# A change to a kernel

A Trainium2 kernel in raw Bass. Each change is traced through the code before it is run; then its result is given, and at the end why.

## The inputs

From the reference program:

~~~python
kernel_name = 'mk_gnn_resnorm_d2_gnn_r8_538fb1'
~~~

The reference program's inputs, by name, type and shape:

~~~text
x: float32 [6250, 64]
src: int32 [206250]
dst: int32 [206250]
edge_attr_64: float32 [206250, 64]
L0_gnn_W: float32 [128, 256]
L0_gnn_att: float32 [1, 4, 128]
L0_gnn_bias: float32 [64]
L0_gnn_bn_gamma: float32 [4]
L0_gnn_bn_beta: float32 [4]
L1_gnn_W1: float32 [64, 64]
L1_gnn_b1: float32 [64]
L1_gnn_W2: float32 [64, 64]
L1_gnn_b2: float32 [64]
~~~

## The kernel

This version passes the check below. Parts that the changes do not touch are left out, as marked.

~~~python
import concourse.bass as bass
from concourse import mybir
from contextlib import ExitStack
fp32 = mybir.dt.float32
bf16 = mybir.dt.bfloat16
i32 = mybir.dt.int32
ALU = mybir.AluOpType
ACT = mybir.ActivationFunctionType
AX = mybir.AxisListType
P = 128
D = 64
H = 4
C = H * D
K = 8
UT = 2
BU = 6
PRE = 3
# ... lines 18 to 27 left out
LANE = C + D + 1
RW = DOT + DOTS
# ... lines 30 to 77 left out
def rounds(eng, n, emit, start=0):
# ... lines 79 to 94 left out
        def two(i, first=first, h=h):
# ... lines 96 to 100 left out
def before(i, j, depth, width):
    return (j - depth, i + 1) if j >= depth else (j - depth + width, i)
# ... lines 103 to 110 left out
def gnn_kernel(nc, x, src, dst, ea, W, att, bias, gamma, beta, W1, b1, W2, b2, out):
# ... lines 112 to 119 left out
    def sb(ctx, name, shape, dt, side=None):
        return ctx.enter_context(nc.sbuf_tensor(own(name), shape, dt, side=side))
    def ps(ctx, name, shape, dt):
        return ctx.enter_context(nc.psum_tensor(own(name), shape, dt))
    def sem(ctx, name):
        if ctx not in stages:
            stages[ctx] = []
            ctx.callback(give_back, ctx)
        stages[ctx].append(nc.alloc_semaphore(own(name)))
        return stages[ctx][-1]
# ... lines 130 to 132 left out
    with top:
# ... lines 134 to 143 left out
        m["io128"] = sb(top, "io128", [P, P], fp32)
        m["io128b"] = sb(top, "io128b", [P, P], bf16)
# ... lines 146 to 151 left out
        m["W2d"] = sb(top, "W2d", [P, C], fp32)
# ... lines 153 to 176 left out
        with ExitStack() as edge:
            m["sums"] = sb(edge, "sums_lanes", [P, H + 1, z.TT], fp32)
# ... lines 179 to 189 left out
            m["parts0"] = sb(top, "parts0", [P, NB, PARTS, D], bf16, side="right")
# ... lines 191 to 195 left out
            m["early"] = [sb(top, f"adj_early{j}", [P, NB, P], bf16, side="right") for j in range(EARLY)]
# ... lines 197 to 208 left out
def key_stage(nc, z, m, sb, ps, sem, x, src, dst):
    NB, HB, NG, T = z.NB, z.HB, z.NG, z.NG * K
    with ExitStack() as ctx:
# ... lines 212 to 300 left out
        def _(eng):
# ... lines 302 to 306 left out
            with nc.allow_non_contiguous_dma(reason="one number of each row"):
# ... lines 308 to 347 left out
        def _(eng):
# ... lines 349 to 354 left out
            eng.iota(m["io128"][:, :], [[1, P]], base=0, channel_multiplier=0,
                     allow_small_or_imprecise_dtypes=True).then_inc(made, 1)
            eng.iota(m["io128b"][:, :], [[1, P]], base=0, channel_multiplier=0,
# ... lines 358 to 370 left out
            eng.memset(blank[:, :, LANE:LANE + 1], 1.0).then_inc(blanked, 1)
# ... lines 372 to 385 left out
        def _(eng):
            eng.wait_ge(made, 9)
            c = Count()
            eng.tensor_scalar(m["ident"][:, :], m["io128"][:, :], m["pidx"][:, 0:1], None,
                              ALU.is_equal).then_inc(v, c.up() and 1)
            eng.tensor_scalar(m["identb"][:, :], m["io128"][:, :], m["pidx"][:, 0:1], None,
                              ALU.is_equal).then_inc(v, c.up() and 1)
            eng.tensor_scalar(m["tri"][:, :], m["io128"][:, :], m["pidx"][:, 0:1], None,
# ... lines 394 to 404 left out
            eng.tensor_scalar(lean[:, :], m["io128"][:, 0:HB], -1.0, 0.5, ALU.mult, ALU.add).then_inc(leaning, 1)
# ... lines 406 to 415 left out
            eng.tensor_scalar(from8[:, :], m["io128"][:, 0:REL], base8[:, 0:1], 1.0, ALU.add,
# ... lines 417 to 528 left out
            for h in range(2):
                eng.tensor_scalar(gone[:, h, :], uni[0:1, h, :], 0.0, None, ALU.is_equal).then_inc(v, c.up() and 1)
                eng.tensor_scalar(spare[:, h, :], m["io128"][0:1, 0:HB], float(z.NUH[h] + 1), None,
# ... lines 532 to 570 left out
def tally_stage(nc, z, m, sb, ps, sem):
    HB, NG = z.HB, z.NG
    with ExitStack() as ctx:
# ... lines 574 to 627 left out
        def _(eng):
            def counts(i, first=False, last=False):
                for j in range(2):
                    eng.wait_ge(oh_ready[j], i + 1)
                    eng.matmul(psc[:, 0:K * HB], m["onesb"][:, :], oh[j][:, :], start=(first and j == 0),
                               stop=(last and j == 1), skip_group_check=True).then_inc(oh_used[j], 1)
# ... lines 634 to 639 left out
def spread_stage(nc, z, m, sb, ps, sem, ea, att):
# ... lines 641 to 643 left out
    with ExitStack() as ctx:
# ... lines 645 to 649 left out
        eaT = [sb(ctx, f"eaT{j}", [P, K // 2, P], fp32) for j in range(2)]
# ... lines 651 to 653 left out
        lg = [sb(ctx, f"lgS{h}", [P, 2, 2 * C], fp32) for h in range(2)]
# ... lines 655 to 664 left out
        pre = [ps(ctx, f"preS{h}", [P, 2, 2 * C], fp32) for h in range(2)]
# ... lines 666 to 807 left out
        def _(eng):
# ... lines 809 to 824 left out
            def rank(b, s, h, between):
# ... lines 826 to 842 left out
                with nc.allow_low_precision(reason="one whole number under 2**24 in each sum"):
                    eng.tensor_reduce(idx[s][:, :], ranks[:, :, :], AX.X, ALU.add).then_inc(idx_ready, 1)
            def columns(b, s, q):
# ... lines 846 to 848 left out
                o, c = before(t, q, 2, GQ)
# ... lines 850 to 854 left out
            def lanes(b, s, q):
                r = q % 2
                shape = [P, GT, P // WIDE, WIDE]
                eng.tensor_tensor(one_s[r][:, :, :].rearrange("p k (a w) -> p k a w", w=WIDE),
                                  m["io128b"][:, None, :].rearrange("p k (a w) -> p k a w", w=WIDE).to_broadcast(shape),
                                  pair[q][:, :, 0, None, :].to_broadcast(shape), ALU.is_equal).then_inc(cols_made[q], 1)
            def adj(b, s, q):
                columns(b, s, q)
                lanes(b, s, q)
# ... lines 864 to 885 left out
            def body(b, s, h=1):
                nxt = later(b, s, 1)
                def between(k):
                    if dense(b):
                        (columns, lanes)[k](b, s, 1)
# ... lines 891 to 905 left out
                if dense(nxt[0]):
                    lanes(*nxt, 0)
# ... lines 908 to 921 left out
        def _(eng):
# ... lines 923 to 934 left out
            def softplus(b, s, h):
# ... lines 936 to 938 left out
                eng.activation(lg[h][:, :, :], pre[h][:, :, :], ACT.Exp,
                               accum_out=m["exps"][:, span(2 * t + h, 1)]).then_inc(exp_done[h], 1)
                eng.wait_ge(exp_done[h], t + 1)
                eng.activation(rows[s][:, 4 * h:4 * h + 4, 0:C].rearrange("p (a q) c -> p q a c", q=2),
                               lg[h][:, :, :].rearrange("p q (a c) -> p q a c", c=C), ACT.Ln,
                               bias=1.0).then_inc(out_ready[h], 1)
            def evacuate(b, s):
# ... lines 946 to 948 left out
                eng.activation(eaT[s % 2][:, :, :], turned[:, :, :], ACT.Copy).then_inc(evacuated, 1)
# ... lines 950 to 970 left out
            def one(b, u):
                for s in range(NR_BUF):
                    body(b, s, u)
            def two(i):
                for u in range(2):
                    one(2 * i + u, u)
# ... lines 977 to 979 left out
            if NB % 2:
                one(NB - 1, 0)
# ... lines 982 to 985 left out
        def _(eng):
# ... lines 987 to 995 left out
            def count(b, s):
# ... lines 997 to 1000 left out
                eng.matmul(psr[:, 0:(K + 1) * HB], m["tri"][:, :], oh[j][:, :, :].rearrange("p k h -> p (k h)"),
                           start=True, stop=False, skip_group_check=True)
                for d in range(1, K + 1):
                    mm = eng.matmul(psr[:, d * HB:(K + 1) * HB], m["onesb"][:, :],
                                    oh[j][:, 0:K + 1 - d, :].rearrange("p k h -> p (k h)"),
                                    start=False, stop=(d == K), skip_group_check=True)
                mm.then_inc(ranked, 1)
            def product(b, s, h):
# ... lines 1009 to 1012 left out
                for a in range(2):
                    for q in range(2):
                        eng.matmul(pre[h][:, q, a * C:(a + 1) * C], eaT[j][q * D:(q + 1) * D, 2 * h + a, :],
                                   m["W2d"][q * D:(q + 1) * D, :], start=(a == 0), stop=False, skip_group_check=True)
                eng.wait_ge(ohT_made, t + 1)
                eng.wait_ge(win_in[j], (turns(b, s) + 1) * 16)
                for a in range(2):
                    for q in range(2):
                        mm = eng.matmul(pre[h][:, q, a * C:(a + 1) * C], ohT[j][0:PW, :, 4 * h + 2 * a + q],
                                        win[j][0:PW, :], start=False, stop=True, skip_group_check=True)
                mm.then_inc(pre_ready[h], 1)
            def degrees(b, u):
# ... lines 1025 to 1027 left out
                for c in range(0, NB, DEG):
                    n = min(DEG, NB - c)
                    mm = eng.matmul(turned[:, 0:n, :], m["onesb"][:, :],
                                    cnts[u][:, c:c + n, :, :].rearrange("p c g d -> p c (g d)"),
                                    start=(c == 0), stop=(c + n == NB), skip_group_check=True)
                mm.then_inc(deg_ready, 1)
            def adj(b, s, q):
                t = step(b, s)
                r = q % 2
                o, c = before(t, q, 2, GQ)
# ... lines 1038 to 1061 left out
            def one(b, u):
                for s in range(NR_BUF):
                    body(b, s, u)
            def two(i):
                for u in range(2):
                    one(2 * i + u, u)
# ... lines 1068 to 1071 left out
            if NB % 2:
                one(NB - 1, 0)
            after(eng, body)
def sort_stage(nc, z, m, sb, ps, sem):
    HB, NG, T = z.HB, z.NG, z.NG * K
    n_sort = NG // 2
    with ExitStack() as ctx:
# ... lines 1079 to 1123 left out
        def _(eng):
            steps = 6
            def hots(i, j):
# ... lines 1127 to 1132 left out
                eng.tensor_tensor(
                    ohlo[j][:, :, :], m["io128b"][:, None, :].to_broadcast([P, K, P]),
# ... lines 1135 to 1171 left out
        def _(eng):
            def products(i):
                for j in range(2):
                    eng.wait_ge(oh_ready[j], (i + 1) * 2)
                    wait(eng, summed[j], i)
                    eng.matmul(psr[j][:, 0:(K + 1) * HB], m["tri"][:, :],
                               oh[j][:, :, :].rearrange("p k h -> p (k h)"), start=True, stop=False,
                               skip_group_check=True)
                    for d in range(1, K + 1):
                        mm = eng.matmul(psr[j][:, d * HB:(K + 1) * HB], m["onesb"][:, :],
                                        oh[j][:, 0:K + 1 - d, :].rearrange("p k h -> p (k h)"),
                                        start=False, stop=(d == K), skip_group_check=True)
                    mm.then_inc(ranked[j], 1)
                    for k in range(K):
                        mm = eng.matmul(psd[:, 0:HB], ohlo[j][:, k, :], oh[j][:, k, :], start=False,
                                        stop=False, skip_group_check=True)
                    mm.then_inc(oh_used[j], 1)
            eng.wait_ge(cleared, 2)
            eng.matmul(psd[:, 0:HB], m["onesb"][:, :], oh[0][:, K, :], start=True, stop=False, skip_group_check=True)
            rounds(eng, n_sort, products)
            eng.matmul(psd[:, 0:HB], m["onesb"][:, :], oh[0][:, K, :], start=False, stop=True,
                       skip_group_check=True).then_inc(deg_ready, 1)
def chunk_transform(nc, z, ctx, sb, ps, sem, m, name, source, w_sb, w_dma, cols, finish, each=None, set_up=None):
# ... lines 1195 to 1199 left out
    per = 512 // cols
# ... lines 1201 to 1266 left out
def table_stage(nc, z, m, sb, ps, sem, W):
# ... lines 1268 to 1271 left out
    with ExitStack() as ctx:
# ... lines 1273 to 1296 left out
        def _(eng):
            for j in range(2):
                eng.dma_start(Wsb[j * D:(j + 1) * D, :], W[0:D, :]).then_inc(w_in, 16)
            for j in range(2):
                eng.dma_start(m["W2d"][j * D:(j + 1) * D, :], W[D:2 * D, :]).then_inc(half_in, 16)
# ... lines 1302 to 1314 left out
        def _(eng):
            eng.memset(fill[:, :, :], 0.0).then_inc(zeroed, 1)
            eng.memset(blank[:, :], 0.0).then_inc(zeroed, 1)
            eng.wait_ge(zeroed, 2)
            eng.memset(fill[:, :, LANE:LANE + 1], 1.0).then_inc(zeroed, 1)
            eng.wait_ge(zeroed, 3)
            for b in range(HB):
                fill_last(eng, z, m, rows, fill, 0, b, filled)
            eng.wait_ge(filled, 16 * HB)
        @block.tensor
        def _(eng):
            def turn(p):
                wait(eng, xT_ready, p - NT + 1)
                eng.transpose(psT[p % NT][0:width(p) * D, 0:P],
                              m["xn"][:, 2 * p:2 * p + width(p), :].rearrange("p b d -> p (b d)"), m["ident"][:, :])\
                   .then_inc(turned, 1)
            eng.wait_ge(w_in, 32)
            for p in range(NT):
                turn(p)
            for p in range(NP):
                eng.wait_ge(xT_ready, p + 1)
                wait(eng, rest1, p - NW + 1)
                for j in range(width(p)):
                    mm = eng.matmul(psW[p % NW][:, j, 0:C], xT[p % NT][j * D:(j + 1) * D, :],
                                    Wsb[j * D:(j + 1) * D, :], start=True, stop=True)
                mm.then_inc(times, 1)
                if p + NT < NP:
                    turn(p + NT)
        @block.scalar
        def _(eng):
            def keep_turned(p):
                eng.wait_ge(turned, p + 1)
                wait(eng, times, p - NT + 1)
                w = width(p) * D
                eng.activation(xT[p % NT][0:w, :], psT[p % NT][0:w, 0:P], ACT.Copy).then_inc(xT_ready, 1)
            def cast_hi(p):
                if p % PER == 0:
                    c = p // PER
                    wait(eng, spilled[c % NBITS], c // NBITS * 16)
                eng.wait_ge(times, p + 1)
                eng.activation(own(p, 0), psW[p % NW][:, 0:width(p), 0:C], ACT.Copy).then_inc(hi, 1)
            def cast_mid(p):
                eng.wait_ge(rest1, p + 1)
                eng.activation(own(p, 1), left(p), ACT.Copy).then_inc(mid, 1)
            for s in range(NP + 2):
                if s < NP:
                    keep_turned(s)
                if 0 <= s - 1 < NP:
                    cast_hi(s - 1)
                if 0 <= s - 2 < NP:
                    cast_mid(s - 2)
        @block.vector
        def _(eng):
            def subtract_hi(p):
                eng.wait_ge(hi, p + 1)
                wait(eng, lo, p - NR + 1)
                eng.tensor_tensor(left(p), psW[p % NW][:, 0:width(p), 0:C], own(p, 0), ALU.subtract).then_inc(rest1, 1)
            def subtract_mid(p):
                eng.wait_ge(mid, p + 1)
                eng.tensor_tensor(left(p), left(p), own(p, 1), ALU.subtract).then_inc(rest2, 1)
                eng.wait_ge(rest2, p + 1)
                eng.tensor_copy(own(p, 2), left(p)).then_inc(lo, 1)
            for s in range(NP + 1):
                if s < NP:
                    subtract_hi(s)
                if s >= 1:
                    subtract_mid(s - 1)
def half_stage(nc, z, m, sb, ps, sem, att):
    HB, NU = z.HB, z.NU
    n_it = NU // BU
    with ExitStack() as ctx:
        P3 = sb(ctx, "P3h", [P, HB, PARTS, C], bf16)
        buf = [sb(ctx, f"bufh{j}", [P, UT, 2, C], fp32) for j in range(BU)]
        side = [sb(ctx, f"side{j}", [P, UT, RW - C], fp32) for j in range(BU)]
        one = [sb(ctx, f"one{q}", [P, UT, P], bf16) for q in range(PRE)]
        eaC = [sb(ctx, f"eaC{q}", [P, UT, D], fp32) for q in range(2)]
        eaT = [sb(ctx, f"eaTh{q}", [P, P], fp32) for q in range(2)]
        oneT = [sb(ctx, f"oneT{q}", [P, UT * P], bf16) for q in range(2)]
        lg = [sb(ctx, f"lg{q}", [P, UT, C], fp32) for q in range(PRE)]
        attb = sb(ctx, "attb", [P, 2, H, D], fp32)
        junk = [sb(ctx, f"junk{q}", [P, UT * H, 2, D], bf16) for q in range(2)]
        sums = sb(ctx, "sums", [P, BU * UT * H], fp32)
# ... lines 1397 to 1403 stand in the diff
            sp_read = (sems(s) for s in (
# ... lines 1405 to 1410 stand in the diff
        begun_sums = sem(ctx, "sums_begun")
        block = ctx.enter_context(nc.Block())
        rows = [r.rearrange("(u p k) c -> u p k c", p=P, k=UT) for r in m["rows"]]
        def tiles(i, j, h):
            h = int(i >= z.its[0]) if isinstance(i, int) else h
            return rows[h][span((i - h * z.its[0]) * BU + j, 1)].rearrange("o p k c -> (o p) k c")
        def last(i):
            return isinstance(i, int) and i == n_it - 1
        @block.sync
        def _(eng):
            eng.dma_start(P3[:, :, :, :].rearrange("p b n c -> p b (n c)"),
                          m["ptab"].rearrange("(b p n) c -> p b (n c)", p=P, n=PARTS)).then_inc(parts_in, 16)
            for n in range(2):
                eng.dma_start(attb[:, 1 - n, :, :], att[:, :, n * D:(n + 1) * D].to_broadcast([P, H, D]))\
                   .then_inc(att_in, 16)
            def load_side(i, j, h):
                wait(eng, ea_kept[j], i)
                wait(eng, one_ready[j], i)
                eng.dma_start(side[j][:, :, :], tiles(i, j, h)[:, :, C:RW]).then_inc(side_in[j], 16)
            def load_out(i, j, h):
                wait(eng, sp_read[j], i)
                eng.dma_start(buf[j][:, :, 0, DOTS * D:C], tiles(i, j, h)[:, :, DOTS * D:C]).then_inc(out_in[j], 16)
            def body(i, h):
                for j in range(BU):
                    load_out(i, j, h)
                    if not (last(i) and j + AHEAD >= BU):
                        load_side(*seg(i, j + AHEAD, BU), h)
            for j in range(AHEAD):
                load_side(0, j, 0)
            paired_parts(eng, z.its, body)
        @block.gpsimd
        def _(eng):
            def body(i, h):
                for j in range(BU):
                    o, c = before(i, j, PRE, BU)
                    eng.wait_ge(side_in[j], (i + 1) * 16)
                    wait(eng, o_turned[o], c)
                    eng.sem_inc(keeping, 1)
                    eng.tensor_scalar(one[j % PRE][:, 1, :], m["io128b"][:, :], side[j][:, 1, LANE - C:LANE - C + 1], 0.0,
                                      ALU.add, ALU.is_equal).then_inc(second_ready[j], 1)
                    eng.tensor_copy(m["sums"][:, 0:1 + DOTS, span((i * BU + j) * UT, UT)],
                                    side[j][:, :, LANE - C:RW - C].rearrange("p k n -> p n k"))\
                       .then_inc(begun_sums, 1)
                    o, c = before(i, j, 2, BU)
                    wait(eng, x_turned[o], c)
                    eng.sem_inc(keeping, 1)
                    eng.tensor_copy(eaC[j % 2][:, :, :], side[j][:, :, 0:D]).then_inc(ea_kept[j], 1)
            paired_parts(eng, z.its, body)
        @block.vector
        def _(eng):
            def places(i, j):
                q = j % PRE
# ... lines 1463 to 1469 stand in the diff
                o, c = before(i, j, 2, BU)
                eng.wait_ge(out_in[j], (i + 1) * 16)
                eng.wait_ge(sp_ready[j], i + 1)
                wait(eng, sp_read[o], c)
                if j == 0:
                    wait(eng, kept, i)
                for k in range(UT):
                    for h in range(H):
                        n = (j * UT + k) * H + h
# ... lines 1479 to 1490 stand in the diff
                for j in range(BU):
                    if not (last(i) and j + PRE >= BU):
                        places(*seg(i, j + PRE, BU))
                    finish(i, j)
                eng.wait_ge(sp_read[BU - 1], i + 1)
                w = BU * UT
                made = sums[:, :].rearrange("p (t h) -> p h t", h=H)
                eng.tensor_copy(m["alpha"][:, DOTS:H, span(i * w, w)], made[:, DOTS:H, :])
                eng.wait_ge(begun_sums, (i + 1) * BU)
# ... lines 1500 to 1505 stand in the diff
        @block.scalar
        def _(eng):
            def evacuate(i, j):
                q = j % 2
                o, c = before(i, j, 2, BU)
                wait(eng, pre_ready[o], c)
                eng.wait_ge(x_turned[j], i + 1)
                eng.activation(eaT[q][:, :], psx[q], ACT.Copy).then_inc(x_evac[j], 1)
                eng.activation(oneT[q][:, :], pso[q], ACT.Copy).then_inc(o_evac[j], 1)
            def softplus(i, j):
                q = j % PRE
# ... lines 1517 to 1523 stand in the diff
                eng.activation(buf[j][:, :, 1, 0:C], lg[q][:, :, :], ACT.Ln, bias=1.0).then_inc(sp_ready[j], 1)
            def body(i, h):
                for j in range(BU):
                    if not (last(i) and j + 2 >= BU):
                        evacuate(*seg(i, j + 2, BU))
                    if not (last(i) and j + 1 >= BU):
                        softplus(*seg(i, j + 1, BU))
            eng.preload_act_table_set("natural_log_exp_and_others")
            evacuate(0, 0)
            evacuate(0, 1)
            softplus(0, 0)
            paired_parts(eng, z.its, body)
        @block.tensor
        def _(eng):
            def turn(i, j):
                q = j % 2
                o, c = before(i, j, 2, BU)
                eng.wait_ge(one_ready[j], i + 1)
                eng.wait_ge(second_ready[j], i + 1)
                wait(eng, o_evac[o], c)
                for k in range(UT):
                    mm = eng.transpose(pso[q][:, k * P:(k + 1) * P], one[j % PRE][:, k, :], m["identb"][:, :])
                mm.then_inc(o_turned[j], 1)
                eng.wait_ge(ea_kept[j], i + 1)
                eng.transpose(psx[q], eaC[q][:, :, :].rearrange("p k d -> p (k d)"), m["ident"][:, :]).then_inc(x_turned[j], 1)
            def product(i, j, b):
                q = j % 2
                o, c = before(i, j, PRE, BU)
# ... lines 1552 to 1563 stand in the diff
            def body(i, h):
                for j in range(BU):
                    b = eng.value_load(m["blkS"][0:1, 0, span(i * BU + j, 1)], min_val=0, max_val=HB - 1)
                    if not (last(i) and j + 1 >= BU):
                        turn(*seg(i, j + 1, BU))
                    product(i, j, b)
            eng.wait_ge(parts_in, 16)
            turn(0, 0)
            paired_parts(eng, z.its, body)
def edge_stage(nc, z, m, sb, ps, sem, att, W):
    HB, NU = z.HB, z.NU
    n_it = NU // BU
    with ExitStack() as ctx:
        P3 = sb(ctx, "P3g", [P, HB, PARTS, C], bf16)
        Wsb = sb(ctx, "Wg", [P, C], fp32)
        buf = [sb(ctx, f"buf{j}", [P, UT, 2 * D + 2], fp32) for j in range(BU)]
        one = [sb(ctx, f"one{q}", [P, UT, P], bf16) for q in range(PRE)]
        dist = [sb(ctx, f"dist_e{q}", [P, UT - 1, P], bf16) for q in range(PRE)]
        xeT = [sb(ctx, f"xeT{q}", [P, UT * P], fp32) for q in range(2)]
        oneT = [sb(ctx, f"oneT{q}", [P, UT * P], bf16) for q in range(2)]
        lg = [sb(ctx, f"lg{q}", [P, UT * 2 * C], fp32) for q in range(PRE)]
        sp = [sb(ctx, f"sp{q}", [P, UT, 2, H, D], fp32) for q in range(2)]
        attb = sb(ctx, "attb", [P, 2, H, D], fp32)
        junk = [sb(ctx, f"junk{q}", [P, UT * H, 2, D], bf16) for q in range(2)]
        sums = sb(ctx, "sums", [P, BU * UT * H], fp32)
        turned = [ps(ctx, f"turned{q}", [P, 512], fp32) for q in range(2)]
        psx = [t[:, 0:UT * P] for t in turned]
        pso = [t[:, UT * P:UT * P + UT * P // 2].bitcast(bf16) for t in turned]
        pre = [ps(ctx, f"pre{q}", [P, UT, 2, C], fp32) for q in range(PRE)]
        def sems(name, n=BU):
            return [sem(ctx, f"{name}{j}") for j in range(n)]
        row_in, got, lo_kept, one_ready, x_turned, o_turned, x_evac, o_evac, pre_ready, exp_done, ln_done, \
            sp_ready, sp_read, stored = (sems(s) for s in (
                "row_in", "got", "lo_kept", "one_ready", "x_turned", "o_turned", "x_evac", "o_evac",
                "pre_ready", "exp_done", "ln_done", "sp_ready", "sp_read", "stored"))
        att_in = sem(ctx, "att_in")
        dist_ready = sem(ctx, "dist_ready")
        parts_in = sem(ctx, "partsg_in")
        begun = sem(ctx, "gather_begun")
        storing = sem(ctx, "store_begun")
        kept = sem(ctx, "sums_kept")
        block = ctx.enter_context(nc.Block())
        rows = [r.rearrange("(u p k) c -> u p k c", p=P, k=UT) for r in m["rows"]]
        def tiles(i, j, h):
            h = int(i >= z.its[0]) if isinstance(i, int) else h
            return rows[h][span((i - h * z.its[0]) * BU + j, 1)].rearrange("o p k c -> (o p) k c")
        def last(i):
            return isinstance(i, int) and i == n_it - 1
        @block.sync
        def _(eng):
            eng.dma_start(Wsb[:, :], W).then_inc(parts_in, 16)
            eng.dma_start(P3[:, :, :, :].rearrange("p b n c -> p b (n c)"),
                          m["ptab"].rearrange("(b p n) c -> p b (n c)", p=P, n=PARTS)).then_inc(parts_in, 16)
            for n in range(2):
                eng.dma_start(attb[:, n, :, :], att[:, :, n * D:(n + 1) * D].to_broadcast([P, H, D]))\
                   .then_inc(att_in, 16)
            def load(i, j, h):
                wait(eng, x_turned[j], i)
                wait(eng, lo_kept[j], i)
                eng.dma_start(buf[j][:, :, D:2 * D + 2], tiles(i, j, h)[:, :, C:DOT]).then_inc(row_in[j], 16)
            def store(i, j, h):
                q = j % 2
                eng.wait_ge(sp_ready[j], i + 1)
                eng.sem_inc(storing, 1)
                eng.dma_start(tiles(i, j, h)[:, :, 0:C],
                              sp[q][:, :, 1, :, :].rearrange("p k h d -> p k (h d)")).then_inc(stored[j], 16)
            def body(i, h):
                for j in range(BU):
                    store(i, j, h)
                    if not last(i):
                        load(i + 1, j, h)
            for j in range(BU):
                load(0, j, 0)
            paired_parts(eng, z.its, body)
            for j in range(BU):
                eng.wait_ge(stored[j], n_it * 16)
        @block.gpsimd
        def _(eng):
            def gather(i, h):
                for j in range(BU):
# ... lines 1644 to 1652 left out
        def _(eng):
            def places(i, j):
                q = j % PRE
                o, c = before(i, j, PRE, BU)
                eng.wait_ge(row_in[j], (i + 1) * 16)
                wait(eng, o_turned[o], c)
                eng.tensor_scalar(one[q][:, 0, :], m["io128b"][:, :], buf[j][:, 0, 2 * D + 1:2 * D + 2], 0.0,
                                  ALU.add, ALU.is_equal).then_inc(one_ready[j], 1)
                eng.tensor_copy(m["nloA"][:, span((i * BU + j) * UT, UT)], buf[j][:, :, 2 * D + 1]).then_inc(lo_kept[j], 1)
            def finish(i, j):
                q = j % 2
                o, c = before(i, j, 2, BU)
# ... lines 1665 to 1667 left out
                eng.scalar_tensor_tensor(sp[q][:, :, :, :, :].rearrange("p k s h d -> p (k s h d)"),
                                         lg[j % PRE][:, :], CAP_SP,
                                         pre[j % PRE][:, :, :, :].rearrange("p k s c -> p (k s c)"),
# ... lines 1671 to 1674 left out
                for k in range(UT):
                    for h in range(H):
                        n = (j * UT + k) * H + h
                        ins = eng.tensor_tensor_reduce(junk[q][:, k * H + h, :, :], sp[q][:, k, :, h, :],
                                                       attb[:, :, h, :], 1.0, 0.0, ALU.mult, ALU.add,
                                                       sums[:, n:n + 1])
                ins.then_inc(sp_read[j], 1)
            def body(i, h):
                for j in range(BU):
                    if not (last(i) and j + PRE >= BU):
                        places(*seg(i, j + PRE, BU))
# ... lines 1686 to 1691 left out
            for j in range(PRE):
# ... lines 1693 to 1695 left out
        def _(eng):
            def places(i, j):
                q = j % PRE
                o, c = before(i, j, PRE, BU)
                eng.wait_ge(row_in[j], (i + 1) * 16)
                wait(eng, o_turned[o], c)
                distances(eng, dist[q], m["io128b"][:, :], lambda k: buf[j][:, 1, 2 * D + 1:2 * D + 2])\
                    .then_inc(dist_ready, 1)
                eng.wait_ge(dist_ready, i * BU + j + 1)
                near(eng, one[q][:, 1:UT, :], dist[q]).then_inc(one_ready[j], 1)
            def evacuate(i, j):
                q = j % 2
                o, c = before(i, j, 2, BU)
# ... lines 1709 to 1711 left out
                eng.activation(oneT[q][:, :], pso[q], ACT.Copy).then_inc(o_evac[j], 1)
            def softplus(i, j):
                q = j % PRE
                o, c = before(i, j, PRE, BU)
                eng.wait_ge(pre_ready[j], i + 1)
                wait(eng, sp_ready[o], c)
                eng.activation(lg[q][:, :], pre[q][:, :, :, :].rearrange("p k s c -> p (k s c)"), ACT.Exp)\
                   .then_inc(exp_done[j], 1)
                eng.wait_ge(exp_done[j], i + 1)
                eng.activation(lg[q][:, :], lg[q][:, :], ACT.Ln, bias=1.0).then_inc(ln_done[j], 1)
            def body(i, h):
                for j in range(BU):
                    if not (last(i) and j + PRE >= BU):
                        places(*seg(i, j + PRE, BU))
# ... lines 1726 to 1730 left out
            for j in range(PRE):
# ... lines 1732 to 1737 left out
        def _(eng):
            def turn(i, j):
                q = j % 2
                o, c = before(i, j, 2, BU)
# ... lines 1742 to 1744 left out
                for k in range(UT):
                    mm = eng.transpose(pso[q][:, k * P:(k + 1) * P], one[j % PRE][:, k, :], m["identb"][:, :])
# ... lines 1747 to 1750 left out
            def product(i, j, b):
                q = j % 2
                o, c = before(i, j, PRE, BU)
                eng.wait_ge(o_evac[j], i + 1)
                wait(eng, sp_ready[o], c)
                for k in range(UT):
                    xt = xeT[q][:, k * P:(k + 1) * P]
                    eng.matmul(pre[j % PRE][:, k, 1, :], xt, Wsb[:, :], start=True, stop=True)
                    eng.matmul(pre[j % PRE][:, k, 0, :], xt[D:2 * D, :], Wsb[D:2 * D, :], start=True, stop=False,
                               skip_group_check=True)
                    for n in range(3):
                        mm = eng.matmul(pre[j % PRE][:, k, 0, :], oneT[q][:, k * P:(k + 1) * P],
                                        P3[:, bass.ds(b, 1), n, :].rearrange("p o c -> p (o c)"), start=False,
                                        stop=(n == 2), skip_group_check=True)
# ... lines 1765 to 1783 left out
def softmax_stage(nc, z, m, sb, ps, sem, gamma, beta):
    TT = z.TT
    A = m["alpha"]
    with ExitStack() as ctx:
# ... lines 1788 to 1806 left out
            sem(ctx, f"sm_{s}") for s in ("sums", "centred", "squares", "var", "root", "capped", "maxima", "diag"))
# ... lines 1808 to 1814 left out
        def _(eng):
            def exp(n, h):
                eng.wait_ge(capped, n * H + h + 1)
                eng.activation(t1[:, h, :], t1[:, h, :], ACT.Exp).then_inc(exp_done, 1)
# ... lines 1819 to 1889 left out
def node_max_stage(nc, z, m, sb, ps, sem):
    A = m["alpha"]
    with ExitStack() as ctx:
# ... lines 1893 to 1921 left out
        def _(eng):
            def block_of(i, k):
                return eng.value_load(m["blkS"][0:1, 0, span(i, 1)], min_val=0, max_val=z.HB - 1)
            def maxima(i):
                b = block_of(i, 0)
                for k in range(UT):
                    t = i * UT + k
                    for h in range(H):
                        ins = eng.tensor_scalar(pick[:, h, :], m["io128"][:, :], loA[:, span(t, 1)],
# ... lines 1931 to 1938 left out
            def take_off(i):
                for k in range(UT):
                    t = i * UT + k
                    eng.tensor_scalar(hot[:, :], m["io128"][:, :], loA[:, span(t, 1)], None,
# ... lines 1943 to 1973 left out
def weight_stage(nc, z, m, sb, ps, sem, bias):
    A = m["alpha"]
    with ExitStack() as ctx:
# ... lines 1977 to 1994 left out
        def _(eng):
            eng.wait_ge(negated, 1)
            for h in range(H):
                eng.activation(A[:, h, :], A[:, h, :], ACT.Exp, bias=less[:, h:h + 1]).then_inc(exp_done, 1)
def message_stage(nc, z, m, sb, ps, sem):
    n_it = z.NU // BU
    with ExitStack() as ctx:
        oj = [sb(ctx, f"oj{j}", [P, UT, H, D], fp32) for j in range(BU)]
        ND = BU
        msg = [sb(ctx, f"msg{q}", [P, UT, C + H], fp32) for q in range(ND)]
        one = [sb(ctx, f"onem{q}", [P, UT, P], fp32) for q in range(ND)]
# ... lines 2006 to 2047 left out
        def _(eng):
            def away(i, j):
                o, c = before(i, j, ND, BU)
                wait(eng, summed[o], c)
                for k in range(UT if j in BOTH else 1):
                    ins = eng.activation(dist[j % ND][:, k, :], m["io128"][:, :], ACT.Abs,
                                         bias=m["nloA"][:, span((i * BU + j) * UT + k, 1)])
                ins.then_inc(dist_ready, 1)
            def body(i, h):
                for j in range(BU):
# ... lines 2058 to 2061 left out
                    eng.activation(one[j % ND][:, 0:n, :], dist[j % ND][:, 0:n, :], ACT.Relu, bias=1.0,
# ... lines 2063 to 2069 left out
        def _(eng):
            def product(i, j):
                q = j % ND
                o, c = before(i, j, ND, BU)
                t = (i * BU + j) * UT
                wait(eng, summed[o], c)
                if j not in BOTH:
                    eng.tensor_scalar(one[q][:, 1, :], m["io128b"][:, :], m["nloA"][:, span(t + 1, 1)], 0.0, ALU.add,
# ... lines 2078 to 2084 left out
            def add(i, j, b):
                eng.wait_ge(summed[j], i + 1)
                o, c = before(i, j, 1, BU)
# ... lines 2088 to 2100 left out
        def _(eng):
            def sums(i, h):
                for j in range(BU):
# ... lines 2104 to 2110 left out
                    for k in range(UT):
                        mm = eng.matmul(psm[j][:, 0:C + H], one[q][:, k, :], msg[q][:, k, :], start=(k == 0),
# ... lines 2113 to 2561 left out
def gather_stage(nc, z, m, sb, ps, sem, n):
    n_it = z.NUD // BU
    with ExitStack() as ctx:
# ... lines 2565 to 2568 left out
        one = [sb(ctx, f"oneg{n}{q}", [P, UT, P], fp32) for q in range(2)]
# ... lines 2570 to 2614 left out
        def _(eng):
            eng.wait_ge(cleared, 1)
            eng.wait_ge(rd_in, 16)
            def places(i, a, j):
                s, q = a * BU + j, j % 2
                o, c = before(i, s, 2, NS)
                wait(eng, summed[o], c)
                for k in range(UT):
                    t = ((2 * i + a) * BU + j) * UT + k
                    eng.tensor_scalar(one[q][:, k, :], m["io128"][:, :],
                                      rd[:, span(t, 1), 1],
                                      None, ALU.is_equal).then_inc(one_ready[s], 1)
            def add(i, a, j):
# ... lines 2628 to 2631 left out
                o, c = before(i, s, 1, NS)
# ... lines 2633 to 2641 left out
        def _(eng):
            def emit(i, a):
                for j in range(BU):
                    s, q = a * BU + j, j % 2
                    o, c = before(i, s, BU, NS)
# ... lines 2647 to 2649 left out
                    for k in range(UT):
                        mm = eng.matmul(psg[j][:, 0:D], one[q][:, k, :], g[s][:, k, :], start=(k == 0),
# ... lines 2652 to 2711 left out
~~~

## The check

Each version is built for the chip and then run in the instruction-level simulator with its race detector on. The run must end, and the outputs must be finite and agree with the reference within bounds. A version can fail by a data race, a semaphore race, a deadlock, NaN or inf, wrong values, a read of memory that it has not written, or a refusal by the build. The simulator fills memory that was never written with NaN and refuses most reads of bytes that still belong to an earlier tile.

## Change 1, to the kernel above

~~~diff
--- before.py
+++ after.py
@@ -1397,7 +1397,9 @@
         turned = [ps(ctx, f"turned{q}", [P, 512], fp32) for q in range(2)]
         psx = [t[:, 0:P] for t in turned]
         pso = [t[:, UT * P:UT * P + UT * P // 2].bitcast(bf16) for t in turned]
-        pre = [ps(ctx, f"pre{q}", [P, UT, 2 * C], fp32) for q in range(PRE)]
+        pre = [ps(ctx, f"pre{q}", [P, UT, C], fp32) for q in range(PRE)]
+        attp = ps(ctx, "attp", [P, 2, H, D], fp32)
+        lanes = ps(ctx, "lanes_h", [P, 512], fp32)
         def sems(name, n=BU):
             return [sem(ctx, f"{name}{j}") for j in range(n)]
         side_in, out_in, ea_kept, one_ready, second_ready, x_turned, o_turned, x_evac, o_evac, pre_ready, exp_done, sp_ready, \
@@ -1405,6 +1407,7 @@
                 "side_in", "out_in", "ea_kept", "one_ready", "second_ready", "x_turned", "o_turned", "x_evac", "o_evac",
                 "pre_ready", "exp_done", "sp_ready", "sp_read"))
         att_in = sem(ctx, "att_in")
+        att_kept = sem(ctx, "att_kept")
         parts_in = sem(ctx, "parts_in")
         keeping = sem(ctx, "keeping")
         kept = sem(ctx, "sums_kept")
@@ -1463,7 +1466,7 @@
                 o, c = before(i, j, PRE, BU)
                 eng.wait_ge(side_in[j], (i + 1) * 16)
                 wait(eng, o_turned[o], c)
-                eng.tensor_scalar(one[q][:, 0, :], m["io128b"][:, :], side[j][:, 0, LANE - C:LANE - C + 1], 0.0,
+                eng.tensor_scalar(one[q][:, 0, :], lanes[:, 0:P], side[j][:, 0, LANE - C:LANE - C + 1], 0.0,
                                   ALU.add, ALU.is_equal).then_inc(one_ready[j], 1)
             def finish(i, j):
                 q = j % 2
@@ -1479,12 +1482,12 @@
                         if h < DOTS:
                             ins = eng.tensor_tensor_reduce(junk[q][:, k * H + h, 0, :],
                                                            buf[j][:, k, 1, h * D:(h + 1) * D],
-                                                           attb[:, 1, h, :], 1.0, 0.0, ALU.mult, ALU.add,
+                                                           attp[:, 1, h, :], 1.0, 0.0, ALU.mult, ALU.add,
                                                            sums[:, n:n + 1])
                         else:
                             ins = eng.tensor_tensor_reduce(junk[q][:, k * H + h, :, :],
                                                            buf[j][:, k, :, h * D:(h + 1) * D],
-                                                           attb[:, :, h, :], 1.0, 0.0, ALU.mult, ALU.add,
+                                                           attp[:, :, h, :], 1.0, 0.0, ALU.mult, ALU.add,
                                                            sums[:, n:n + 1])
                 ins.then_inc(sp_read[j], 1)
             def body(i, h):
@@ -1500,6 +1503,9 @@
                 eng.tensor_tensor(m["alpha"][:, 0:DOTS, span(i * w, w)], m["alpha"][:, 0:DOTS, span(i * w, w)],
                                   made[:, 0:DOTS, :], ALU.add).then_inc(kept, 1)
             eng.wait_ge(att_in, 32)
+            eng.tensor_copy(attp[:, :, :, :], attb[:, :, :, :]).then_inc(att_kept, 1)
+            eng.tensor_copy(lanes[:, 0:P], m["io128"][:, :]).then_inc(att_kept, 1)
+            eng.wait_ge(att_kept, 2)
             for j in range(PRE):
                 places(0, j)
             paired_parts(eng, z.its, body)
@@ -1517,7 +1523,7 @@
                 o, c = before(i, j, PRE, BU)
                 eng.wait_ge(pre_ready[j], i + 1)
                 wait(eng, sp_ready[o], c)
-                eng.activation(lg[q][:, :, :], pre[q][:, :, 0:C], ACT.Exp,
+                eng.activation(lg[q][:, :, :], pre[q][:, :, :], ACT.Exp,
                                accum_out=m["exps"][:, span(2 * z.NG + i * BU + j, 1)]).then_inc(exp_done[j], 1)
                 eng.wait_ge(exp_done[j], i + 1)
                 wait(eng, sp_read[j], i)
@@ -1552,12 +1558,12 @@
                 eng.wait_ge(x_evac[j], i + 1)
                 wait(eng, exp_done[o], c)
                 for k in range(UT):
-                    eng.matmul(pre[j % PRE][:, k, 0:C], eaT[q][k * D:(k + 1) * D, :], m["W2d"][k * D:(k + 1) * D, :],
-                               start=True, stop=False, skip_group_check=True)
+                    eng.matmul(pre[j % PRE][:, k, :], eaT[q][k * D:(k + 1) * D, :], m["W2d"][k * D:(k + 1) * D, :],
+                               start=(k == 0), stop=False, skip_group_check=True)
                 eng.wait_ge(o_evac[j], i + 1)
                 for k in range(UT):
                     for n in range(PARTS):
-                        mm = eng.matmul(pre[j % PRE][:, k, 0:C], oneT[q][:, k * P:(k + 1) * P],
+                        mm = eng.matmul(pre[j % PRE][:, k, :], oneT[q][:, k * P:(k + 1) * P],
                                         P3[:, bass.ds(b, 1), n, :].rearrange("p o c -> p (o c)"), start=False,
                                         stop=(n == PARTS - 1), skip_group_check=True)
                 mm.then_inc(pre_ready[j], 1)
~~~

### Trace

1. The hunks in order.
 - PSUM allocation: `pre` goes from `[P, UT, 2 * C]` to `[P, UT, C]`. `attp` `[P, 2, H, D]` fp32 and `lanes` `[P, 512]` fp32 are new.
 - Semaphore `att_kept` is new.
 - `places` on the vector queue reads `lanes[:, 0:P]` in place of `m["io128b"]`.
 - `finish` reads `attp` in place of `attb`, in both reduce forms.
 - Vector set-up: two copies fill `attp` and `lanes`, each adding 1 to `att_kept`, then a wait for 2.
 - `softplus` reads `pre[q][:, :, :]` in place of `0:C`.
 - `product` writes `pre[j % PRE][:, k, :]`. The first matmuls use `start=(k == 0)` in place of `start=True`.

2. PSUM space. C = 4·64 = 256. Before, each `pre` took 2·512·4 = 4096 B, two banks, so 3·2 + 2 (`turned`) = 8 banks. Now each `pre` takes 2·256·4 = 2048 B, one bank. The total is 3 + 2 + 1 (`attp`, 2·4·64·4 = 2048 B) + 1 (`lanes`, 2048 B) = 7 banks. All tensors are whole banks. Space closes, and each matmul output of 256 fp32 stays inside one bank.

3. Who writes `attp` and `lanes` before the first read? `eng.wait_ge(att_in, 32)` covers both loads of `attb`, 16 each. The copy fills all 512 columns of `attp`. The second copy fills columns 0 to 127 of `lanes` from `m["io128"]`, written by the iota in the key stage, and only `0:P` is read. Then `eng.wait_ge(att_kept, 2)` stands before `places(0, j)` for j = 0, 1, 2 and before every `finish`. Only these two instructions increment the semaphore, once each, and 2 is their sum, so no other increment can meet the wait. The same-engine read-after-write is covered by a semaphore, as the Trainium skill on the Vector engine requires.

4. Are the new operands legal? `tensor_scalar` has one PSUM tensor input and a `[P, 1]` fp32 pointer scalar in SBUF; its output `one[q]` is bf16 in SBUF. `tensor_tensor_reduce` has `buf[j]` in SBUF and `attp` in PSUM, one PSUM tensor input only. The copies write fp32 into PSUM, the 4-byte dtype needed there. GpSimd still reads `m["io128b"]` for `one[..][:, 1, :]` and touches no PSUM. `attp[:, :, h, :]` is 2 runs of 64 at a step of 256, matching `buf[j][:, k, :, h*D:(h+1)*D]` in shape. `attp[:, 1, h, :]` matches the 64-wide form. These close.

5. Do the values change? `lanes` holds 0..127 in fp32 and `io128b` the same whole numbers in bf16, exact up to 256. The test `lanes + side == 0` gives the same hot lane. `attp` is an fp32 copy of `attb`, with the `1 - n` order kept. Values agree.

6. Could another engine collide in the new banks? Only the vector queue reads or writes `attp` and `lanes`, and neither shares a bank with `pre` or `turned`. Scalar reads `pre[q]` only after `pre_ready[j]`. At product (0,3), `before(0, 3, 3, 6)` gives o = 0, c = 1, so the matmul into `pre[0]` waits for `exp_done[0]` ≥ 1. At (1,0), o = 3, c = 1: `exp_done[3]` ≥ 1, the last reader of `pre[0]`. On the last trip, i = n_it − 1 and j = 5 wait on `exp_done[2]` ≥ n_it. The Exp reads both k halves in one instruction, so its completion frees the whole bank. No cross-engine conflict.

7. Does the single start clear bits that another group needs? In one `product`:
 - k = 0: `start=True` clears the bits of the whole bank in four quadrants, writes columns 0..255 and sets their bits.
 - k = 1: `start=False` into columns 256..511, whose bits are clear, so it overwrites.
 - The PARTS matmuls for k = 0, then k = 1, find set bits and add.
 Had `start=True` stayed for k = 1, the bits of k = 0 would be lost; `start=(k == 0)` avoids that. `mm.then_inc(pre_ready[j], 1)` is on the last matmul. The accumulation values close.

8. Which rows of the array do the first two matmuls use? Their operands are `eaT[q][k * D:(k + 1) * D, :]` and `m["W2d"][k * D:(k + 1) * D, :]`. For k = 0 these are partitions 0..63, row tile 0. For k = 1 they are partitions 64..127, row tile 64. Both contract over 64 rows and write 128 partitions. Before the change k = 0 wrote bytes 0..1023 of the first bank and k = 1 wrote bytes 2048..3071, the second bank. Now k = 0 writes 0..1023 and k = 1 writes 1024..2047 of one bank, in all four quadrants.

9. Does queue order make that safe? The Trainium skill's PSUM page says different row tiles cannot access one PSUM bank at the same time, that software must synchronise them, and that two such writes of one tiling mode into one bank × quadrant raise `PSUM_COLLISION`. Its TensorE page says matmuls in different row groups run concurrently, starting about 4 ns apart, and start and complete in program order. Between the k = 0 and k = 1 matmuls stands no wait and no instruction at all. With 256 columns each they would overlap. So on the chip this is a bank conflict in the very first `product(0, 0, b)` and in every later one.

10. Does other printed code do the same? In `spread_stage` the row tile of the `W2d` matmuls is q, and `pre[h][:, q, a * C:(a + 1) * C]` with shape `[P, 2, 2 * C]` gives each q its own bank; among the `W2d` matmuls within a bank only a varies, on one row tile. In `edge_stage`, the `Wsb` matmul into `pre[..][:, k, 1, :]` uses all 128 rows and the one into `pre[..][:, k, 0, :]` only rows 64..127. A full-array matmul overlaps those rows, so these are not two disjoint row tiles. In `table_stage` the shape of `psW` is left out. The old padding to `2 * C` in the half stage kept the same separation.

11. After the pair: `oneT[q][:, k * P:(k + 1) * P]` and `P3` span 128 rows, so those matmuls are in full-array form and not one of two disjoint row tiles. The conflict is confined to the two `W2d` matmuls per product.

12. Weighing. Space, operands, first writes, counts and accumulation bits all close. One fault stands: rows 0..63 and rows 64..127 write one bank with nothing between them. The results in issue order would be right, so wrong values, NaN and deadlock are not expected. If the race detector models row tiles, it reports a PSUM bank conflict at the first product. If it treats one engine's matmuls as ordered, the version passes; which of the two holds is not in the printed lines. The forecast is the bank conflict, with real weight left on a pass.

Verdict before the run: it fails with a data race (chance of passing: 42 in 100).

### Result

The version failed with a data race.

~~~text
PsumBankConflict: PSUM bank conflict (core 0): PE WRITE(pre0) and the earlier PE WRITE(pre0) both use PSUM bank 2, partitions 0-31, and nothing orders them: the earlier instruction is PE instruction #8955 and engine PE is only synchronized with PE instructions through #8951. PSUM collision: two Tensor Engine matmuls from different row tiles (stationary operands at SBUF partitions 0 and 64, tiling mode 64x128) write the same PSUM bank quadrant (partitions 0-127 and 0-127) without ordering. The PE array runs different row tiles of one tiling mode concurrently; on trn2 this is NRT error 1004 (PSUM_COLLISION) at 4 or more fp32 columns per matmul and silently wrong sums at 1-2 columns.
Prior Instruction I-14011 :  PE Matmult wait:S[x_evac0]>=1 out=[dt.float32@pre0_set:[[512, 128], [1, 256]]] in=[dt.float32@W2d_set:[[256, 64], [1, 256]], dt.float32@eaTh0_set:[[128, 64], [1, 128]]] start_tensor_calc=True stop_tensor_calc=False tile_size=(64, 128) tile_position=(0, 0) 
Current Instruction I-14012 :  PE Matmult out=[dt.float32@pre0_set+256:[[512, 128], [1, 256]]] in=[dt.float32@W2d_set+16384:[[256, 64], [1, 256]], dt.float32@eaTh0_set+8192:[[128, 64], [1, 128]]] start_tensor_calc=False stop_tensor_calc=False tile_size=(64, 128) tile_position=(64, 0) 
~~~

## Trying a fix

Step 9 found this fault: I-14011 at `tile_position=(0, 0)` and I-14012 at `(64, 0)` write the two halves of `pre0`, PSUM bank 2. A completion wait between the `W2d` matmuls must order them; separate banks would need 10 of 8. Other printed stages stay as they are.

~~~diff
--- before.py
+++ after.py
@@ -1409,4 +1409,5 @@
         att_in = sem(ctx, "att_in")
         att_kept = sem(ctx, "att_kept")
+        half_done = sem(ctx, "half_done")
         parts_in = sem(ctx, "parts_in")
         keeping = sem(ctx, "keeping")
@@ -1559,6 +1560,10 @@
                 wait(eng, exp_done[o], c)
                 for k in range(UT):
-                    eng.matmul(pre[j % PRE][:, k, :], eaT[q][k * D:(k + 1) * D, :], m["W2d"][k * D:(k + 1) * D, :],
-                               start=(k == 0), stop=False, skip_group_check=True)
+                    if k > 0:
+                        eng.wait_ge(half_done, i * BU + j + 1)
+                    mm = eng.matmul(pre[j % PRE][:, k, :], eaT[q][k * D:(k + 1) * D, :], m["W2d"][k * D:(k + 1) * D, :],
+                                    start=(k == 0), stop=False, skip_group_check=True)
+                    if k == 0:
+                        mm.then_inc(half_done, 1)
                 eng.wait_ge(o_evac[j], i + 1)
                 for k in range(UT):
~~~

Each product adds one to `half_done` on its k = 0 matmul and waits for `i * BU + j + 1` before k = 1, so the row tiles no longer overlap. Later increments follow that wait on the same queue, and the producer precedes it, so neither a semaphore race nor a deadlock is expected. PSUM stays at 7 banks. The remaining risk is a fault hidden behind the first conflict, such as one in the PSUM operands of the vector queue. Chance of passing: 88 in 100.

The patched version passed the check.

The run confirms that ordering the two `W2d` matmuls on `half_done` is enough for the check; the patched version was not run on a chip. The count `i * BU + j + 1` rests on `paired_parts`, whose lines are left out, running `body` once for each i in order; the pass agrees with that. It cures the fault, keeps the whole change and gives up that pair's overlap. "A completion wait ... must order them" is too strong: "10 of 8" holds for three padded `pre` tensors, while two would take 4 + 2 + 1 + 1 = 8 banks.

## Why change 1 failed

The message states the deciding rule, and the Trainium skill's PSUM page agrees: different row tiles of one tiling mode may not write one bank × quadrant at once; the disjoint columns here did not help. `start=(k == 0)` settles the written-bits and orders nothing. The passing kernel had `2 * C`, so each k had its own bank.

A run on a chip would meet the fault too: the skill page measured error 1004 at 4 or more fp32 columns, and each matmul here writes 256 (this kernel on a chip: not run).

The trace in hindsight. The forecast was right. Step 9 decided it, on the row tiles and columns set out in step 8. The bank sums of step 2, the `exp_done` counts of step 6 and the bit order of step 7 recount the same. The result settles the doubt left in step 12: the race detector does model row tiles and does not take queue order as enough. Step 10 left `psW` open because its shape is left out. Step 11's view that the 128-row matmuls stay clear of the pair fits the message, which limits the rule to different row tiles of one tiling mode, and the patched version, which passed with `W2d` matmuls and 128-row matmuls still writing the same bank.

To carry over. When a PSUM tensor is shrunk so that slices once in separate banks share one, compare the start partitions of the stationary operands: matmuls of different row tiles of one tiling mode that write the same quadrant of partitions need separate banks, or an ordering wait or an explicit drain between them, even on disjoint columns and with the start flags corrected.
